# A change to a kernel

A Trainium2 kernel in Tile for eight cores. Each change is traced through the code before it is run; then its result is given, and at the end why.

## The inputs

From the reference program:

~~~python
kernel_name = 'mk_cond_resid_d2_seqx_r4_3ade89'
~~~

The reference program's inputs, by name, type and shape, before any split over the cores:

~~~text
x: bfloat16 [128, 64, 1024]
cond_128: bfloat16 [128, 128]
fside_S_0: bfloat16 [64]
L0_cond_weight: bfloat16 [64, 16, 9]
L0_cond_c_weight: bfloat16 [64, 128]
L1_cond_W0: bfloat16 [128, 128]
L1_cond_b0: bfloat16 [128]
L1_cond_W1: bfloat16 [128, 128]
L1_cond_b1: bfloat16 [128]
L1_cond_W2: bfloat16 [128, 8]
L1_cond_b2: bfloat16 [8]
L1_cond_weight: bfloat16 [8, 64, 64, 1]
L1_cond_bias_k: bfloat16 [8, 64]
~~~

## The kernel

This version passes the check below.

~~~python
import numpy as np
from concourse import mybir, bass
from concourse.libnrt import PhysicalAddress, get_dma_mask_from_physical, logical_to_physical_core_id
BF = mybir.dt.bfloat16
F32 = mybir.dt.float32
ALU = mybir.AluOpType
ACTF = mybir.ActivationFunctionType
NP = 8
GROUPS = [(0, 1), (1, 2), (2, 4), (4, 6), (6, 8)]
def input_shard_spec():
    m = ("core_a", "core_b", "hbm")
    return {"x": (m, None, None), "cond_128": (m, None)}
def _phys(lg, arm):
    return logical_to_physical_core_id(lg, arm.node_id_4, trn_type="TRN2")
def _nbits(m):
    return bin(m).count("1")
PIECES = [(0, u, u + 256) for u in range(0, 1024, 256)] + [(1, 0, 512), (1, 512, 1024)] + [(i, 0, 1024) for i in range(2, NP)]
SAME, CROSS = (1, 2, 3), (4, 5, 6, 7)
SEMS = (
    [(SAME, (k,)) for k in range(6)]
    + [(SAME, p) for p in ((6,), (8, 9), (10, 11))]
    + [((1,), (7,)), ((2, 3), (7,))]
    + [(CROSS, (k,)) for k in range(8)]
    + [(CROSS, (8, 9)), (CROSS, (10, 11))]
)
def _sem(r, k):
    return [r in q and k in p for q, p in SEMS].index(True)
def _store_order():
    items = []
    ready = {}
    link = 0.0
    for k, (i, u, v) in enumerate(PIECES):
        t = (8.4, 9.0, 10.95, 11.8, 12.85, 14.8)[k] if i < 2 else 11.6 + 3.18 * i
        items.append((t, (0,), k))
        before = link
        link = max(link, t + 0.5) + 4.86 * (v - u) / 1024
        direct = t + 1.55 + 0.6 * (v - u) / 1024
        lag = (1.0, 0.8) if i < 2 else (1.9, 1.9)
        ready[k] = {1: direct, 2: max(direct, before + lag[0]), 3: max(direct, before + lag[0])}
        ready[k].update((r, link + lag[1]) for r in CROSS)
    for q, p in SEMS:
        when = max(ready[k][r] for k in p for r in q)
        for k in p:
            i, u, v = PIECES[k]
            items += [(when, q, k)] if v - u < 1024 else [(when, (r,), k) for r in q]
    return [(q, k) for _, q, k in sorted(items, key=lambda it: it[0])]
def kernel(tc, ins, outs):
    nc = tc.nc
    out = outs[0]
    x = ins["x"]
    with (
        tc.sbuf_pool(name="const", bufs=1) as cp,
        tc.sbuf_pool(name="work", bufs=3) as wp,
        tc.psum_pool(name="pprep", bufs=2) as pprep,
        tc.psum_pool(name="pag", bufs=1) as pag,
        tc.psum_pool(name="pconv", bufs=5) as pconv,
    ):
        recv = [cp.tile([128, 7, 1024], BF, name=f"recv{i}") for i in range(NP)]
        res = [cp.tile([128, 1024], BF, name=f"res{i}") for i in range(NP)]
        xg = [cp.tile([128, 2 * (b - a), 1032], BF, name=f"xg{a}") for a, b in GROUPS]
        xt = [xg[g][:, 2 * (i - a) : 2 * (i - a) + 2] for i in range(NP) for g, (a, b) in enumerate(GROUPS) if a <= i < b]
        with tc.manual_schedule():
            pid = _compute(tc, nc, ins, x, cp, wp, pprep, pag, pconv, res, xg, xt)
        with tc.collective(replica_groups=[list(range(8))], shared_outs=[r[:] for r in recv], sems=len(SEMS)) as cc:
            for arm in tc.SwitchCoreId([mybir.EngineType.Pool]):
                lgc = arm.logical
                r = lgc % 8
                dst = _phys(lgc - r, arm)
                pa = PhysicalAddress.from_phys(dst)
                if r != 0:
                    mask = get_dma_mask_from_physical(arm.pa.phys, dst)
                    for k, (i, u, v) in enumerate(PIECES):
                        cc.remote_dma(
                            recv[i][:, r - 1, u:v], res[i][:, u:v], remote_sem=cc.sems[_sem(r, k)], pid=pa.pnc,
                            routing_id=pa.rid, dma_engine_mask=mask,
                        )
                else:
                    cc.wait_entry_barrier(synchronizes=[q[:] for q in recv])
                    for sem, (q, p) in zip(cc.sems, SEMS):
                        n = sum(_nbits(get_dma_mask_from_physical(_phys(lgc + rr, arm), arm.pa.phys)) for rr in q) * len(p)
                        cc.wait_inc(sem, n, acquire=[recv[PIECES[k][0]][:, q[0] - 1 : q[-1], PIECES[k][1] : PIECES[k][2]] for k in p])
        with tc.If(pid == 0):
            for q, k in _store_order():
                i, u, v = PIECES[k]
                dst = out.rearrange("(r n b) c l -> n (b c) r l", r=8, n=NP)[i]
                src = res[i][:, u:v].unsqueeze(1) if q[0] == 0 else recv[i][:, q[0] - 1 : q[-1], u:v]
                nc.sync.dma_start(out=dst[:, q[0] : q[-1] + 1, u:v], in_=src)
def _compute(tc, nc, ins, x, cp, wp, pprep, pag, pconv, res, xg, xt):
    c_sb = cp.tile([16, 128], BF, name="c_sb")
    nc.sync.dma_start(out=c_sb[:], in_=ins["cond_128"][:, :])
    w0 = cp.tile([128, 128], BF, name="w0")
    nc.sync.dma_start(out=w0[:], in_=ins["L1_cond_W0"][:, :])
    bc = cp.tile([128, 3], BF, name="bc")
    rows = cp.tile([1, 8], BF, name="rows")
    b2r = rows[:]
    nc.sync.dma_start(out=bc[:, 0:1], in_=ins["L1_cond_b0"][:].unsqueeze(1))
    w1 = cp.tile([128, 128], BF, name="w1")
    nc.sync.dma_start(out=w1[:], in_=ins["L1_cond_W1"][:, :])
    nc.sync.dma_start(out=bc[:, 1:2], in_=ins["L1_cond_b1"][:].unsqueeze(1))
    w2 = cp.tile([128, 8], BF, name="w2")
    nc.sync.dma_start(out=w2[:], in_=ins["L1_cond_W2"][:, :])
    def load_x(g, eng=nc.sync):
        a, b = GROUPS[g]
        eng.dma_start(out=xg[g][0:64, :, 4:1028], in_=x[2 * a : 2 * b].rearrange("b c l -> c b l"))
    load_x(0)
    warm = cp.tile([128, 128], BF, name="warm")
    nc.vector.memset(warm[:], 0.0)
    dmy = cp.tile([1, 8], F32, name="dmy")
    nc.vector.memset(dmy[:], 0.0)
    dmy2 = cp.tile([1, 8], F32, name="dmy2")
    nc.scalar.activation(dmy2[:], dmy[:], ACTF.Gelu)
    ones = cp.tile([1, 16], BF, name="ones")
    nc.vector.memset(ones[:], 1.0)
    ident = cp.tile([128, 128], BF, name="ident")
    nc.gpsimd.memset(ident[:], 0.0)
    nc.gpsimd.affine_select(
        out=ident[:], in_=ident[:], pattern=[[-1, 128]], compare_op=ALU.not_equal, fill=1.0, base=0, channel_multiplier=1
    )
    nc.gpsimd.dma_start(out=b2r, in_=ins["L1_cond_b2"][:].unsqueeze(0))
    wc = cp.tile([64, 144], BF, name="wc")
    nc.gpsimd.dma_start(out=wc[:], in_=ins["L0_cond_weight"][:, :, :].rearrange("o c k -> o (c k)"))
    for s in range(2):
        nc.gpsimd.dma_start(out=bc[64 * s : 64 * s + 64, 2:3], in_=ins["fside_S_0"][:].unsqueeze(1))
    bkl = cp.tile([128, 4], BF, name="bkl")
    nc.gpsimd.dma_start(out=bkl[:], in_=ins["L1_cond_bias_k"][:, :].rearrange("k (oh ol) -> (k oh) ol", ol=4))
    cw = cp.tile([64, 128], BF, name="cw")
    nc.sync.dma_start(out=cw[:], in_=ins["L0_cond_c_weight"][:, :])
    wk = cp.tile([128, 4, 64], BF, name="wk")
    nc.sync.dma_start(
        out=wk[:].rearrange("p a i -> p (a i)"),
        in_=ins["L1_cond_weight"][:, :, :, :].rearrange("k (oh ol) i u -> (k oh) (ol i u)", ol=4),
    )
    load_x(1)
    load_x(2)
    load_x(3)
    pid = nc.sync.partition_id()
    with tc.If(pid == 0):
        load_x(4)
    for g in range(len(GROUPS)):
        nc.vector.memset(xg[g][:, :, 0:4], 0.0)
        nc.vector.memset(xg[g][:, :, 1028:1032], 0.0)
    at = cp.tile([128, NP, 128], BF, name="at")
    nc.vector.memset(at[:], 0.0)
    wcm = cp.tile([128, 10, 4, 16], BF, name="wcm")
    nc.vector.memset(wcm[0:64], 0.0)
    def shift(i, eng, u=0, v=1031, ss=slice(0, 2)):
        eng.tensor_copy(xt[i][64:128, ss, u:v], xt[i][0:64, ss, u + 1 : v + 1])
    def ps(shape):
        return pprep.tile(shape, F32, tag="prep", name="prep")
    mm = nc.tensor.matmul
    wps = pconv.tile([128, 512], F32, name="cps")
    def warmup(n):
        for _ in range(n):
            mm(wps[:, 0:128], lhsT=warm[:], rhs=warm[:], start=True, stop=True)
    cT_p = ps([128, 16])
    cT = cp.tile([128, 16], BF, name="cT")
    h_p = ps([128, 16])
    h1 = cp.tile([128, 16], BF, name="h1")
    h2_p = ps([128, 16])
    h2 = cp.tile([128, 16], BF, name="h2")
    lg = ps([16, 8])
    warmup(15)
    mm(cT_p[:], lhsT=c_sb[:], rhs=ident[0:16, 0:16], start=True, stop=True)
    nc.vector.tensor_copy(cT[:], cT_p[:])
    gm = cp.tile([64, 4], F32, name="gm")
    m16 = cp.tile([128, 16], BF, name="m16")
    idh = cp.tile([128, 64], F32, name="idh")
    with nc.allow_low_precision("sums of zeros and a single one"):
        nc.vector.tensor_reduce(
            gm[:], ident[0:64, 0:64].rearrange("p (r c) -> p r c", r=4), axis=mybir.AxisListType.X, op=ALU.add
        )
        nc.vector.tensor_reduce(m16[:], ident[:].rearrange("p (k o) -> p o k", o=16), axis=mybir.AxisListType.X, op=ALU.add)
    nc.vector.tensor_tensor(idh[:], ident[:, 0:64], ident[:, 64:128], op=ALU.add)
    sel = cp.tile([16, 2, 64], F32, name="sel")
    even = cp.tile([16, 2], F32, name="even")
    psel = cp.tile([16, 8], F32, name="psel")
    nc.vector.tensor_reduce(even[:], ident[0:16, 0:16].rearrange("p (a s) -> p s a", s=2), axis=mybir.AxisListType.X, op=ALU.add)
    nc.vector.tensor_reduce(psel[:], ident[0:16, 0:16].rearrange("p (a s) -> p a s", s=2), axis=mybir.AxisListType.X, op=ALU.add)
    nc.vector.tensor_copy(sel[:], even[:].unsqueeze(2).to_broadcast([16, 2, 64]))
    warmup(4)
    mm(h_p[:], lhsT=w0[:], rhs=cT[:], start=True, stop=True)
    nc.scalar.activation(h1[:], h_p[:], ACTF.Gelu, bias=bc[:, 0:1])
    warmup(6)
    mm(h2_p[:], lhsT=w1[:], rhs=h1[:], start=True, stop=True)
    nc.scalar.activation(h2[:], h2_p[:], ACTF.Gelu, bias=bc[:, 1:2])
    warmup(5)
    mm(lg[:], lhsT=ones[:], rhs=b2r, start=True, stop=False)
    mm(lg[:], lhsT=h2[:], rhs=w2[:], start=False, stop=True)
    warmup(9)
    nm = cp.tile([16, 1], F32, name="nm")
    nc.vector.tensor_reduce(nm[:], lg[:], axis=mybir.AxisListType.X, op=ALU.max, negate=True)
    attr = cp.tile([16, 8, 16], BF, name="attr")
    se = cp.tile([16, 1], F32, name="se")
    nc.scalar.activation(attr[:], lg[:].unsqueeze(2).to_broadcast([16, 8, 16]), ACTF.Exp, bias=nm[:], accum_out=se[:])
    for h in range(2):
        q = slice(32 * h, 32 * h + 32)
        nc.vector.tensor_tensor(
            wcm[q, 0:9, 2 * h : 2 * h + 2].rearrange("p k r c -> p r c k"),
            wc[q].rearrange("p (c k) -> p c k", k=9).unsqueeze(1).to_broadcast([32, 2, 16, 9]),
            gm[q, 2 * h : 2 * h + 2].unsqueeze(2).unsqueeze(3).to_broadcast([32, 2, 16, 9]),
            op=ALU.mult,
        )
    cw_p = ps([128, 64])
    mm(cw_p[:], lhsT=cw[:], rhs=ident[0:64, 0:64], start=True, stop=True)
    cwT = cp.tile([128, 64], BF, name="cwT")
    nc.scalar.copy(cwT[:], cw_p[:])
    lw_p = ps([128, 5, 64])
    for a in range(5):
        mm(
            lw_p[:, a], lhsT=wcm[0:64, 2 * a : 2 * a + 2].rearrange("p k r c -> p (k r c)"), rhs=ident[0:64, 0:64], start=True,
            stop=(a != 2),
        )
        if a == 2:
            mm(lw_p[:, a], lhsT=ident[0:64, :], rhs=ident[0:64, 0:64], start=False, stop=True)
    lw = cp.tile([128, 5, 64], BF, name="lw")
    nc.scalar.copy(lw[:], lw_p[:])
    shift(0, nc.vector, 0, 264)
    shift(0, nc.gpsimd, 264, 1031, slice(1, 2))
    sed = cp.tile([16, 8], F32, name="sed")
    nc.vector.tensor_scalar(sed[:], psel[:], se[:], 1.0 / 16, op0=ALU.mult, op1=ALU.mult)
    nc.vector.tensor_copy(wcm[64:128], wcm[0:64])
    bkx = cp.tile([128, 16, 4], BF, name="bkx")
    nc.gpsimd.tensor_tensor(
        bkx[:], m16[:].unsqueeze(2).to_broadcast([128, 16, 4]), bkl[:].unsqueeze(1).to_broadcast([128, 16, 4]), op=ALU.mult
    )
    shift(1, nc.gpsimd, ss=slice(1, 2))
    ys = [None] * NP
    def evac(eng, o, p, b):
        if eng == "a":
            nc.scalar.activation(o, p, ACTF.Identity, bias=b)
        else:
            nc.vector.tensor_scalar(o, p, b, None, op0=ALU.add)
    cpss = {}
    def conv_mm(i, u, v, taps=range(5)):
        if (i, u) not in cpss:
            cpss[i, u] = pconv.tile([128, 512], F32, name="cps")
        cps = cpss[i, u]
        for a in taps:
            for s in range(2):
                mm(
                    cps[64 * s : 64 * s + 64, 0 : v - u], lhsT=lw[:, a] if i == 0 else lwf[i][:, a, 64 * s : 64 * s + 64], rhs=xt[i][:, s, u + 2 * a : v + 2 * a],
                    start=(a == 0), stop=(a == 4),
                )
    def conv_out(i, u, v, eng):
        if i == 0:
            if ys[i] is None:
                ys[i] = wp.tile([128, 1024], BF, name="y")
            evac(eng, ys[i][:, u:v], cpss[i, u][:, 0 : v - u], bias[:, i : i + 1])
        else:
            evac(eng, res[i][:, u:v], cpss[i, u][:, 0 : v - u], bias2[:, i : i + 1])
    lwf = {}
    bias2 = cp.tile([128, 8], F32, name="bias2")
    def fold_mm(i):
        f1 = ps([128, 4, 128])
        for a in range(4):
            mm(f1[:, a], lhsT=wcm[:, 2 * a : 2 * a + 2].rearrange("p k r c -> p (k r c)"), rhs=at[:, i], start=True, stop=True)
        f2 = ps([128, 129])
        mm(f2[:, 0:128], lhsT=wcm[:, 8:10].rearrange("p k r c -> p (k r c)"), rhs=at[:, i], start=True, stop=True)
        mm(f2[:, 128:129], lhsT=at[:, i], rhs=biasb[:, i : i + 1], start=True, stop=True)
        lwf[i] = wp.tile([128, 5, 128], BF, name="lwf")
        return f1, f2
    def fold_out(i, f):
        f1, f2 = f
        nc.scalar.copy(lwf[i][:, 0:4], f1[:])
        nc.vector.tensor_copy(lwf[i][:, 4], f2[:, 0:128])
        nc.vector.tensor_scalar(bias2[:, i : i + 1], f2[:, 128:129], aggb[:, i : i + 1], None, op0=ALU.add)
    def stage2(i, u, v, eng):
        ops_ = pconv.tile([128, 512], F32, name="cps")
        mm(ops_[:, 0 : v - u], lhsT=at[:, i], rhs=ys[i][:, u:v], start=True, stop=True)
        evac(eng, res[i][:, u:v], ops_[:, 0 : v - u], aggb[:, i : i + 1])
    NE = 2
    ag_p = []
    def make_R(lo, hi):
        n = 2 * (hi - lo)
        R = cp.tile([128, 16, n], BF, name=f"R{lo}")
        nc.vector.tensor_tensor(
            R[:], aT_p[:, 2 * lo : 2 * hi].unsqueeze(1).to_broadcast([128, 16, n]),
            m16[:].unsqueeze(2).to_broadcast([128, 16, n]), op=ALU.mult,
        )
        return R
    def agg_mm(R, p):
        v = R[:].rearrange("p o (a s) -> p s o a", s=2)
        for ol in range(4):
            for s in range(2):
                mm(p[64 * s : 64 * s + 64, ol], lhsT=wk[:, ol], rhs=v[:, s], start=True, stop=True)
        ag_p.append(p)
    def make_at(i):
        for s in range(2):
            q = slice(64 * s, 64 * s + 64)
            nc.vector.scalar_tensor_tensor(
                at[q, i, q].rearrange("p (h l) -> p l h", l=4), ag_p[i >= NE][q, :, :, i - NE * (i >= NE)], rse[q, i : i + 1],
                idh[q].rearrange("p (h l) -> p l h", l=4), op0=ALU.mult, op1=ALU.add,
            )
    aT_p = pconv.tile([128, 16], F32, tag="cps", name="aT_p")
    mm(aT_p[:], lhsT=attr[:].rearrange("p k o -> p (k o)"), rhs=ident[0:16, 0:16], start=True, stop=True)
    se_p = pconv.tile([128, 8], F32, tag="cps", name="se_p")
    mm(se_p[:], lhsT=sel[:].rearrange("p s i -> p (s i)"), rhs=sed[:], start=True, stop=True)
    R0 = make_R(0, NE)
    rse = cp.tile([128, 8], F32, name="rse")
    nc.vector.reciprocal(rse[:], se_p[:])
    shift(0, nc.vector, 264, 1031, slice(0, 1))
    attT = cp.tile([128, 16], BF, name="attT")
    nc.scalar.copy(attT[:], aT_p[:])
    agg_mm(R0, pconv.tile([128, 4, 16, NE], F32, tag="cps", name="ag0"))
    conv_mm(0, 0, 256, (0, 1))
    bi_p = pconv.tile([128, 8], F32, tag="cps", name="bi_p")
    cTs = cT[:].rearrange("p (a s) -> p s a", s=2)
    for s in range(2):
        mm(bi_p[64 * s : 64 * s + 64], lhsT=cwT[:], rhs=cTs[:, s], start=True, stop=True)
    bias = cp.tile([128, 8], F32, name="bias")
    nc.scalar.activation(bias[:], bi_p[:], ACTF.Identity, bias=bc[:, 2:3])
    conv_mm(0, 0, 256, (2, 3, 4))
    conv_out(0, 0, 256, "a")
    biasb = cp.tile([128, 8], BF, name="biasb")
    nc.scalar.copy(biasb[:], bias[:])
    make_at(0)
    ab_p = ps([128, 8])
    aTs = attT[:].rearrange("p (a s) -> p s a", s=2)
    for s in range(2):
        mm(ab_p[64 * s : 64 * s + 64], lhsT=bkx[:].rearrange("p a b -> p (a b)"), rhs=aTs[:, s], start=True, stop=True)
    aggb = cp.tile([128, 8], F32, name="aggb")
    nc.vector.tensor_tensor(aggb[:], ab_p[:], rse[:], op=ALU.mult)
    make_at(1)
    nc.vector.tensor_tensor(
        wcm[:, 4].rearrange("p r c -> p (r c)"), wcm[:, 4].rearrange("p r c -> p (r c)"), idh[:], op=ALU.add
    )
    conv_mm(0, 256, 512)
    conv_out(0, 256, 512, "v")
    stage2(0, 0, 256, "a")
    f = fold_mm(1)
    fold_out(1, f)
    stage2(0, 256, 512, "v")
    conv_mm(0, 512, 768)
    conv_out(0, 512, 768, "a")
    shift(1, nc.vector, ss=slice(0, 1))
    R2 = make_R(NE, NP)
    conv_mm(0, 768, 1024)
    stage2(0, 512, 768, "a")
    conv_out(0, 768, 1024, "v")
    conv_mm(1, 0, 512, (0, 1))
    agg_mm(R2, pag.tile([128, 4, 16, NP - NE], F32, name="ag1"))
    stage2(0, 768, 1024, "v")
    make_at(2)
    shift(2, nc.vector)
    conv_mm(1, 0, 512, (2, 3, 4))
    conv_out(1, 0, 512, "a")
    conv_mm(1, 512, 1024, (0, 1))
    f = fold_mm(2)
    fold_out(2, f)
    conv_mm(1, 512, 1024, (2, 3, 4))
    conv_out(1, 512, 1024, "v")
    with tc.If(pid != 0):
        gate = cp.tile([1, 16], BF, name="gate")
        nc.sync.dma_start(out=gate[:], in_=res[1][0:1, 512:528])
        load_x(4)
    for i in range(2, NP):
        conv_mm(i, 0, 512)
        conv_out(i, 0, 512, "a")
        if i + 1 < NP:
            make_at(i + 1)
            shift(i + 1, nc.vector)
            f = fold_mm(i + 1)
            fold_out(i + 1, f)
        conv_mm(i, 512, 1024)
        conv_out(i, 512, 1024, "v")
    return pid
~~~

## The check

Each version is built for the chip and then run in the instruction-level simulator with its race detector on. The run must end, and the outputs must be finite and agree with the reference within bounds. A version can fail by a data race, a semaphore race, a deadlock, NaN or inf, wrong values, a read of memory that it has not written, or a refusal by the build. The simulator fills memory that was never written with NaN and refuses most reads of bytes that still belong to an earlier tile. Tile gives a tile its slot at its first write; tiles of one tag take their slots in the order in which the code first writes them, while other ready work may be reordered; a deadlock over slots is found when the kernel is built.

## Change 1, to the kernel above

~~~diff
--- before.py
+++ after.py
@@ -90,7 +90,7 @@
     nc.sync.dma_start(out=c_sb[:], in_=ins["cond_128"][:, :])
     w0 = cp.tile([128, 128], BF, name="w0")
     nc.sync.dma_start(out=w0[:], in_=ins["L1_cond_W0"][:, :])
-    bc = cp.tile([128, 3], BF, name="bc")
+    bc = cp.tile([128, 2], BF, name="bc")
     rows = cp.tile([1, 8], BF, name="rows")
     b2r = rows[:]
     nc.sync.dma_start(out=bc[:, 0:1], in_=ins["L1_cond_b0"][:].unsqueeze(1))
@@ -102,7 +102,20 @@
     def load_x(g, eng=nc.sync):
         a, b = GROUPS[g]
         eng.dma_start(out=xg[g][0:64, :, 4:1028], in_=x[2 * a : 2 * b].rearrange("b c l -> c b l"))
-    load_x(0)
+    def load_wide(u, v):
+        src = x[0:2, :, u:v].rearrange("b c l -> c b l")
+        src = bass.AP(tensor=src.tensor, offset=src.offset, ap=[[1, 2]] + [list(d) for d in src.ap])
+        nc.sync.dma_start(out=xg[0][:, :, 4 + u : 4 + v], in_=src)
+    load_wide(0, 264)
+    load_wide(264, 520)
+    wk = cp.tile([128, 4, 64], BF, name="wk")
+    nc.sync.dma_start(
+        out=wk[:].rearrange("p a i -> p (a i)"),
+        in_=ins["L1_cond_weight"][:, :, :, :].rearrange("k (oh ol) i u -> (k oh) (ol i u)", ol=4),
+    )
+    bkl = cp.tile([128, 4], BF, name="bkl")
+    nc.sync.dma_start(out=bkl[:], in_=ins["L1_cond_bias_k"][:, :].rearrange("k (oh ol) -> (k oh) ol", ol=4))
+    nc.sync.dma_start(out=xg[0][0:64, :, 524:1028], in_=x[0:2, :, 520:1024].rearrange("b c l -> c b l"))
     warm = cp.tile([128, 128], BF, name="warm")
     nc.vector.memset(warm[:], 0.0)
     dmy = cp.tile([1, 8], F32, name="dmy")
@@ -112,24 +125,16 @@
     ones = cp.tile([1, 16], BF, name="ones")
     nc.vector.memset(ones[:], 1.0)
     ident = cp.tile([128, 128], BF, name="ident")
-    nc.gpsimd.memset(ident[:], 0.0)
     nc.gpsimd.affine_select(
-        out=ident[:], in_=ident[:], pattern=[[-1, 128]], compare_op=ALU.not_equal, fill=1.0, base=0, channel_multiplier=1
+        out=ident[:], in_=warm[:], pattern=[[-1, 128]], compare_op=ALU.not_equal, fill=1.0, base=0, channel_multiplier=1
     )
     nc.gpsimd.dma_start(out=b2r, in_=ins["L1_cond_b2"][:].unsqueeze(0))
     wc = cp.tile([64, 144], BF, name="wc")
     nc.gpsimd.dma_start(out=wc[:], in_=ins["L0_cond_weight"][:, :, :].rearrange("o c k -> o (c k)"))
-    for s in range(2):
-        nc.gpsimd.dma_start(out=bc[64 * s : 64 * s + 64, 2:3], in_=ins["fside_S_0"][:].unsqueeze(1))
-    bkl = cp.tile([128, 4], BF, name="bkl")
-    nc.gpsimd.dma_start(out=bkl[:], in_=ins["L1_cond_bias_k"][:, :].rearrange("k (oh ol) -> (k oh) ol", ol=4))
     cw = cp.tile([64, 128], BF, name="cw")
-    nc.sync.dma_start(out=cw[:], in_=ins["L0_cond_c_weight"][:, :])
-    wk = cp.tile([128, 4, 64], BF, name="wk")
-    nc.sync.dma_start(
-        out=wk[:].rearrange("p a i -> p (a i)"),
-        in_=ins["L1_cond_weight"][:, :, :, :].rearrange("k (oh ol) i u -> (k oh) (ol i u)", ol=4),
-    )
+    nc.gpsimd.dma_start(out=cw[:], in_=ins["L0_cond_c_weight"][:, :])
+    fsr = cp.tile([1, 64], BF, name="fsr")
+    nc.gpsimd.dma_start(out=fsr[:], in_=ins["fside_S_0"][:].unsqueeze(0))
     load_x(1)
     load_x(2)
     load_x(3)
@@ -162,12 +167,12 @@
     warmup(15)
     mm(cT_p[:], lhsT=c_sb[:], rhs=ident[0:16, 0:16], start=True, stop=True)
     nc.vector.tensor_copy(cT[:], cT_p[:])
-    gm = cp.tile([64, 4], F32, name="gm")
+    gm = cp.tile([128, 4], F32, name="gm")
     m16 = cp.tile([128, 16], BF, name="m16")
     idh = cp.tile([128, 64], F32, name="idh")
     with nc.allow_low_precision("sums of zeros and a single one"):
         nc.vector.tensor_reduce(
-            gm[:], ident[0:64, 0:64].rearrange("p (r c) -> p r c", r=4), axis=mybir.AxisListType.X, op=ALU.add
+            gm[:], ident[:].rearrange("p (h r c) -> p r h c", h=2, r=4), axis=mybir.AxisListType.XY, op=ALU.add
         )
         nc.vector.tensor_reduce(m16[:], ident[:].rearrange("p (k o) -> p o k", o=16), axis=mybir.AxisListType.X, op=ALU.add)
     nc.vector.tensor_tensor(idh[:], ident[:, 0:64], ident[:, 64:128], op=ALU.add)
@@ -186,43 +191,55 @@
     warmup(5)
     mm(lg[:], lhsT=ones[:], rhs=b2r, start=True, stop=False)
     mm(lg[:], lhsT=h2[:], rhs=w2[:], start=False, stop=True)
-    warmup(9)
+    lw_p = ps([128, 5, 64])
+    taps = wc[:].rearrange("o (c k) -> o k c", k=9)
+    for a in range(5):
+        two = taps[:, 2 * a : 2 * a + 2] if a < 4 else taps[:, 8:9].to_broadcast([64, 2, 16])
+        mm(
+            lw_p[:, a], lhsT=two.unsqueeze(2).to_broadcast([64, 2, 4, 16]), rhs=ident[0:64, 0:64], start=True, stop=(a != 2),
+        )
+        if a == 2:
+            mm(lw_p[:, a], lhsT=ident[0:64, :], rhs=ident[0:64, 0:64], start=False, stop=True)
+    lw = cp.tile([128, 5, 64], BF, name="lw")
+    def mask_lw(lo, hi):
+        nc.vector.tensor_tensor(
+            lw[:, lo:hi].rearrange("p a (r o) -> p a r o", r=4), lw_p[:, lo:hi].rearrange("p a (r o) -> p a r o", r=4),
+            gm[:].unsqueeze(1).unsqueeze(3).to_broadcast([128, hi - lo, 4, 16]), op=ALU.mult,
+        )
     nm = cp.tile([16, 1], F32, name="nm")
     nc.vector.tensor_reduce(nm[:], lg[:], axis=mybir.AxisListType.X, op=ALU.max, negate=True)
+    nmh = cp.tile([16, 1], F32, name="nmh")
+    nc.vector.tensor_scalar(nmh[:], nm[:], 0.5, None, op0=ALU.mult)
+    th = cp.tile([16, 8], F32, name="th")
+    nc.scalar.activation(th[:], lg[:], ACTF.Tanh, bias=nmh[:], scale=0.5)
+    mask_lw(0, 2)
+    nc.vector.tensor_copy(xg[0][64:128, :, 3:4], xg[0][0:64, :, 4:5])
+    den = cp.tile([16, 8], F32, name="den")
+    nc.vector.tensor_scalar(den[:], th[:], -1.0, 1.0, op0=ALU.mult, op1=ALU.add)
+    rden = cp.tile([16, 8], F32, name="rden")
+    nc.vector.reciprocal(rden[:], den[:])
     attr = cp.tile([16, 8, 16], BF, name="attr")
     se = cp.tile([16, 1], F32, name="se")
-    nc.scalar.activation(attr[:], lg[:].unsqueeze(2).to_broadcast([16, 8, 16]), ACTF.Exp, bias=nm[:], accum_out=se[:])
+    nc.vector.scalar_tensor_tensor(
+        attr[:], th[:].unsqueeze(2).to_broadcast([16, 8, 16]), 1.0, rden[:].unsqueeze(2).to_broadcast([16, 8, 16]),
+        op0=ALU.add, op1=ALU.mult, accum_out=se[:],
+    )
+    sed = cp.tile([16, 8], F32, name="sed")
+    nc.vector.tensor_scalar(sed[:], psel[:], se[:], 1.0 / 16, op0=ALU.mult, op1=ALU.mult)
+    mask_lw(2, 5)
     for h in range(2):
         q = slice(32 * h, 32 * h + 32)
-        nc.vector.tensor_tensor(
+        nc.gpsimd.tensor_tensor(
             wcm[q, 0:9, 2 * h : 2 * h + 2].rearrange("p k r c -> p r c k"),
             wc[q].rearrange("p (c k) -> p c k", k=9).unsqueeze(1).to_broadcast([32, 2, 16, 9]),
             gm[q, 2 * h : 2 * h + 2].unsqueeze(2).unsqueeze(3).to_broadcast([32, 2, 16, 9]),
             op=ALU.mult,
         )
-    cw_p = ps([128, 64])
-    mm(cw_p[:], lhsT=cw[:], rhs=ident[0:64, 0:64], start=True, stop=True)
-    cwT = cp.tile([128, 64], BF, name="cwT")
-    nc.scalar.copy(cwT[:], cw_p[:])
-    lw_p = ps([128, 5, 64])
-    for a in range(5):
-        mm(
-            lw_p[:, a], lhsT=wcm[0:64, 2 * a : 2 * a + 2].rearrange("p k r c -> p (k r c)"), rhs=ident[0:64, 0:64], start=True,
-            stop=(a != 2),
-        )
-        if a == 2:
-            mm(lw_p[:, a], lhsT=ident[0:64, :], rhs=ident[0:64, 0:64], start=False, stop=True)
-    lw = cp.tile([128, 5, 64], BF, name="lw")
-    nc.scalar.copy(lw[:], lw_p[:])
-    shift(0, nc.vector, 0, 264)
-    shift(0, nc.gpsimd, 264, 1031, slice(1, 2))
-    sed = cp.tile([16, 8], F32, name="sed")
-    nc.vector.tensor_scalar(sed[:], psel[:], se[:], 1.0 / 16, op0=ALU.mult, op1=ALU.mult)
-    nc.vector.tensor_copy(wcm[64:128], wcm[0:64])
     bkx = cp.tile([128, 16, 4], BF, name="bkx")
     nc.gpsimd.tensor_tensor(
         bkx[:], m16[:].unsqueeze(2).to_broadcast([128, 16, 4]), bkl[:].unsqueeze(1).to_broadcast([128, 16, 4]), op=ALU.mult
     )
+    shift(0, nc.gpsimd, 524, 1031, slice(1, 2))
     shift(1, nc.gpsimd, ss=slice(1, 2))
     ys = [None] * NP
     def evac(eng, o, p, b):
@@ -237,9 +254,10 @@
         cps = cpss[i, u]
         for a in taps:
             for s in range(2):
+                k = 64 if i == 0 and a == 4 else 128
                 mm(
-                    cps[64 * s : 64 * s + 64, 0 : v - u], lhsT=lw[:, a] if i == 0 else lwf[i][:, a, 64 * s : 64 * s + 64], rhs=xt[i][:, s, u + 2 * a : v + 2 * a],
-                    start=(a == 0), stop=(a == 4),
+                    cps[64 * s : 64 * s + 64, 0 : v - u], lhsT=lw[0:k, a] if i == 0 else lwf[i][:, a, 64 * s : 64 * s + 64],
+                    rhs=xt[i][0:k, s, u + 2 * a : v + 2 * a], start=(a == 0), stop=(a == 4),
                 )
     def conv_out(i, u, v, eng):
         if i == 0:
@@ -291,26 +309,31 @@
                 at[q, i, q].rearrange("p (h l) -> p l h", l=4), ag_p[i >= NE][q, :, :, i - NE * (i >= NE)], rse[q, i : i + 1],
                 idh[q].rearrange("p (h l) -> p l h", l=4), op0=ALU.mult, op1=ALU.add,
             )
+    conv_mm(0, 0, 256, (0, 1))
     aT_p = pconv.tile([128, 16], F32, tag="cps", name="aT_p")
     mm(aT_p[:], lhsT=attr[:].rearrange("p k o -> p (k o)"), rhs=ident[0:16, 0:16], start=True, stop=True)
+    cw_p = ps([128, 64])
+    mm(cw_p[:], lhsT=cw[:], rhs=ident[0:64, 0:64], start=True, stop=True)
+    cwT = cp.tile([128, 64], BF, name="cwT")
+    nc.scalar.copy(cwT[:], cw_p[:])
     se_p = pconv.tile([128, 8], F32, tag="cps", name="se_p")
     mm(se_p[:], lhsT=sel[:].rearrange("p s i -> p (s i)"), rhs=sed[:], start=True, stop=True)
+    bi_p = pconv.tile([128, 8], F32, tag="cps", name="bi_p")
+    cTs = cT[:].rearrange("p (a s) -> p s a", s=2)
+    for s in range(2):
+        mm(bi_p[64 * s : 64 * s + 64], lhsT=cwT[:], rhs=cTs[:, s], start=True, stop=False)
+        mm(bi_p[64 * s : 64 * s + 64], lhsT=fsr[:], rhs=ones[:, 0:8], start=False, stop=True)
+    conv_mm(0, 0, 256, (2, 3, 4))
     R0 = make_R(0, NE)
     rse = cp.tile([128, 8], F32, name="rse")
     nc.vector.reciprocal(rse[:], se_p[:])
-    shift(0, nc.vector, 264, 1031, slice(0, 1))
+    agg_mm(R0, pconv.tile([128, 4, 16, NE], F32, tag="cps", name="ag0"))
+    bias = cp.tile([128, 8], F32, name="bias")
+    nc.scalar.copy(bias[:], bi_p[:])
+    nc.vector.tensor_copy(wcm[64:128], wcm[0:64])
+    conv_out(0, 0, 256, "a")
     attT = cp.tile([128, 16], BF, name="attT")
     nc.scalar.copy(attT[:], aT_p[:])
-    agg_mm(R0, pconv.tile([128, 4, 16, NE], F32, tag="cps", name="ag0"))
-    conv_mm(0, 0, 256, (0, 1))
-    bi_p = pconv.tile([128, 8], F32, tag="cps", name="bi_p")
-    cTs = cT[:].rearrange("p (a s) -> p s a", s=2)
-    for s in range(2):
-        mm(bi_p[64 * s : 64 * s + 64], lhsT=cwT[:], rhs=cTs[:, s], start=True, stop=True)
-    bias = cp.tile([128, 8], F32, name="bias")
-    nc.scalar.activation(bias[:], bi_p[:], ACTF.Identity, bias=bc[:, 2:3])
-    conv_mm(0, 0, 256, (2, 3, 4))
-    conv_out(0, 0, 256, "a")
     biasb = cp.tile([128, 8], BF, name="biasb")
     nc.scalar.copy(biasb[:], bias[:])
     make_at(0)
@@ -324,6 +347,7 @@
     nc.vector.tensor_tensor(
         wcm[:, 4].rearrange("p r c -> p (r c)"), wcm[:, 4].rearrange("p r c -> p (r c)"), idh[:], op=ALU.add
     )
+    shift(0, nc.vector, 524, 1031, slice(0, 1))
     conv_mm(0, 256, 512)
     conv_out(0, 256, 512, "v")
     stage2(0, 0, 256, "a")
~~~

### Trace

1. The hunks, in order.
- `bc` shrinks to two columns.
- `load_x(0)` becomes two `load_wide` DMAs, which fill all 128 partitions of `xg[0]`, plus one 64-partition load. `wk` moves up on the sync queue, and `bkl` moves there from the gpsimd queue.
- `ident` is selected from `warm`. `cw` moves to the gpsimd queue, and a new `fsr` [1,64] replaces the third column of `bc`.
- `gm` grows to 128 partitions.
- `lw_p` is now made from `wc` by broadcast and masked by `mask_lw`. Exp becomes Tanh plus vector work. The `wcm` fill moves to gpsimd.
- The `shift(0, ...)` ranges change. Tap pair 4 of piece 0 uses K=64.
- The `cps`-tag order changes, and `bi_p` gains a K=1 matmul.
- `wcm[64:128]` is copied later, and the vector shift of piece 0 moves.

2. Does `load_wide` put the right bytes in the upper half? Its source dims are `[1,2]`, c of 64, b of 2, and l. Partition 64+c, column 4+j therefore gets x[b,c,j+1]. `shift` gives upper column t = lower column t+1, and lower column 5+j holds x[j+1], so the two agree. The first call fills columns 4..267 and the second 268..523. The last upper element is x[520], inside the row of 1024. Source overlap is harmless: the Trainium skill says that a DMA source may repeat elements.

3. Is that DMA accepted? The destination is [128,2,264] and the source [2,64,2,264], with equal counts of 67584. The destination keeps partitions in dim 0, so the skill's warning on later dims stepping partitions does not touch it. The printed lines do not show whether the builder demands equal ranks, so this stays a residual risk.

4. Who writes the rest of upper `xg[0]`?
- Columns 0..2 come from the memset of `0:4`.
- Column 3 comes from that memset and then `xg[0][64:128, :, 3:4]` from lower column 4, later on vector.
- Columns 524..1030 come from `shift`: s=1 on gpsimd and s=0 on vector.
- Column 1031 comes from the memset of `1028:1032`.
No column is left unwritten.

5. Do the conv reads find them written first?
- Piece u=0: taps 0..3 read columns 0..261 on 128 partitions, and tap 4 reads 8..263 with k=64.
- Piece u=256: taps 0..3 read 256..517, below 524, and tap 4 reads lower 264..519.
- Piece u=512 first touches column 524 upper, and both shifts precede it in code order.
- Piece u=768: tap 4 reads lower 776..1031, where the tail is memset.
All are tracked tile accesses and the order closes them.

6. Is dropping the upper half for tap 4 right? Formerly `wcm[:, 9]` was zero, so `lw[64:128, 4]` was zero. Now the upper half holds a repeat of tap 8, but `lw[0:k, a]` with k=64 never reads it. Same sum. A K=64 matmul adding after K=128 ones stays within one accumulation group: the bits are those of the bank and column, and matmuls land in issue order.

7. Are the new lhsT values right? Column (k,r,c) of the broadcast gives lw_p[(k r c), o] = w[o,c,k] for all r. `gm[p, r']` sums `ident` over h and c, so it is 1 where (p%64)//16 == r'. Masking by `gm` on (r', o) leaves r = o//16, exactly the old `wcm` structure. The added identity at a=2 sits at p=o, so the mask keeps it. For a=4 the 8:9 slice broadcasts over two. The operand has three free dims, 2x4x16 with step 0 in the middle, which fits the ISA's 4-D layout. The old stationary operands flattened; whether the builder wants a flat one is not shown. `mask_lw` has one PSUM input and one SBUF input, legal on vector.

8. Does the softmax still hold? With y=(l-m)/2, th=tanh(y), and (1+th)/(1-th)=exp(l-m). `nm` is -m, halved to `nmh`, with scale 0.5. Since y<=0, `den` lies in [1,2], so no division by zero. `attr` is (th+1)*rden. `se` is meant to be the sum of 128 values, 16 times the true sum, and `1.0 / 16` remains. This needs `accum_out` of `scalar_tensor_tensor` to add. The Trainium skill speaks of an accumulator output but does not say which reduction this op picks, so a small risk of wrong values remains.

9. Does any `prep` tile wait forever? First writes run cT_p, h_p, h2_p, lg, lw_p, cw_p, ab_p, then f1 and f2 of each `fold_mm`, with two slots. No later reader blocks them.

10. And the `cps` tag, five slots? Order: wps, cps(0,0), aT_p, se_p, bi_p, then ag0. ag0 takes the slot of wps, whose last writer is `warmup(5)`. cps(0,256) can take se_p's, freed by `rse`, bi_p's or cps(0,0)'s. aT_p is held until `make_R(NE, NP)`, but the other four slots turn over through readers written earlier: bias, `conv_out`, `make_at(1)`. The tile allocates from a free pool, so aT_p does not stop the line.

11. Is each moved read after its writer? `wcm[0:64]`: vector memset, then gpsimd fills, then the vector copy to `64:128`, then the `idh` add, then `fold_mm(1)`. `bkl` and `wk` are still loaded before `bkx` and `agg_mm`. `cw` is loaded before `cw_p`. `attT` is written before `ab_p`. `warm` is memset before `affine_select` and the warmups. No line still reads `bc[:, 2:3]`.

12. Is `bi_p` right? For each s the group starts with cwT (K=128) and ends with `fsr` times ones (K=1), adding fside_S[o] over 8 columns. The halves lie in different quadrants, and the zero region is per bank and quadrant, so the second start does not clear the first.

13. Do cross-engine orders hold? gpsimd touches no PSUM: `wcm`, `wc`, `gm`, `bkx` and the shifts are all SBUF. Reads of lw_p and lg by vector and scalar are ordered by Tile per bank. The old `lw_p` matmuls waited on `wcm`, which the new ones do not read.

14. Forecast: no certain fault appears. The riskiest new access is the wide DMA into `xg[0]`, closed by its matching offsets and full column coverage. Open points are the builder's view of the unequal DMA ranks and the multi-dim lhsT, and the accumulator's reduction. A pass is the likeliest outcome.

Verdict before the run: it passes the check (chance of passing: 77 in 100).

### Result

The version was refused by the build.

~~~text
AssertionError: matmul: the stationary operand (lhsT) lowers to [[144, 64], [1, 2], [0, 4], [9, 16]], which must be a [K, M] pattern with exactly one free dimension (got 4 dims including the partition dim); slice or rearrange lhsT so its free dims merge (the compiler back end: "RHS AP can only have one free dimension")
~~~

## Trying a fix

The message refuses the stationary operand of the new `lw_p` matmuls. `taps` views `wc` as o, k, c; for `a < 4`, `two` takes two taps, and `unsqueeze(2).to_broadcast([64, 2, 4, 16])` adds the repeat. This gives partitions [144, 64], taps [1, 2], a zero step [0, 4] and channels [9, 16]. Three free steps cannot merge into one, although `lhsT` must have exactly one. Step 7 left this open. The same line fails for `a == 4`. A repair can store the 128 columns side by side in k, r, c order before the matmul. A small copy of `wc` does that, keeps `mask_lw`, and leaves the `wcm` fill off this path. Slices of 16 columns would not do, since output partitions start at multiples of 32.

~~~diff
--- before.py
+++ after.py
@@ -194,8 +194,11 @@
     lw_p = ps([128, 5, 64])
     taps = wc[:].rearrange("o (c k) -> o k c", k=9)
+    wrep = cp.tile([64, 10, 4, 16], BF, name="wrep")
+    nc.vector.memset(wrep[:, 9], 0.0)
+    nc.vector.tensor_copy(wrep[:, 0:9], taps.unsqueeze(2).to_broadcast([64, 9, 4, 16]))
     for a in range(5):
-        two = taps[:, 2 * a : 2 * a + 2] if a < 4 else taps[:, 8:9].to_broadcast([64, 2, 16])
         mm(
-            lw_p[:, a], lhsT=two.unsqueeze(2).to_broadcast([64, 2, 4, 16]), rhs=ident[0:64, 0:64], start=True, stop=(a != 2),
+            lw_p[:, a], lhsT=wrep[:, 2 * a : 2 * a + 2].rearrange("p k r c -> p (k r c)"), rhs=ident[0:64, 0:64], start=True,
+            stop=(a != 2),
         )
         if a == 2:
~~~

Each slice of `wrep` is 128 adjacent elements, so `lhsT` merges to one free dimension for all five matmuls. The copy has a partition dimension and three free ones, as the `wcm` fill has. Tap slot 9 is zero, so nothing unwritten is read. `wrep` adds 1280 bytes per partition and no PSUM slot. The remaining risk lies in lines the build had not reached: the `accum_out` of `scalar_tensor_tensor`, the K=1 matmul, and the values from the wide load. Chance of passing: 80 in 100.

The patched version was refused by the build.

~~~text
ValueError: Unable to balance aps with more than 3 dims for APs xg0_125 and x with shapes [128, 2, 1, 264] and [2, 64, 2, 264]; aps [[2064, 128], [1032, 2], [1, 1], [1, 264]] and [[1, 2], [1024, 64], [65536, 2], [1, 264]]
Generated at kernel.py:108
ant_traceback:   File "test.py", line 543, in test_kernel
_ret = kernel(tc, ins, outs)
File "kernel.py", line 63, in kernel
pid = _compute(tc, nc, ins, x, cp, wp, pprep, pag, pconv, res, xg, xt)
File "kernel.py", line 109, in _compute
load_wide(0, 264)
File "kernel.py", line 108, in load_wide
nc.sync.dma_start(out=xg[0][:, :, 4 + u : 4 + v], in_=src)
I-144:  SP DMACopy out=[sym_ap(xg0_125)] in=[sym_ap(x)] queue=qSPDynamicHW mode=Copy oob_is_err=True cce_op=AluOpType.bypass single_packet=False ant_dge_precooked=False  update:S[DMAHW6_88]+=16 layer=timed_kernel
~~~

### A second try, on top of the first

The first fault is gone: no `lhsT` is refused. A second one, which it hid, now shows: the first build traced past `load_wide` to the `lw_p` matmuls, so this refusal comes in a later stage. In `load_wide(0, 264)` the source has four dims, [1, 2], [1024, 64], [65536, 2], [1, 264], for half, channel, sample and column. The destination has [2064, 128], [1032, 2] and 264 columns. With the prepended `[1, 2]` the source has four dims that do not merge, against a limit of three. A repair needs three dims per DMA. One DMA per half of partitions supplies them, its source shifted by `s`. One per sample would also have three. `load_wide(264, 520)` has the same slip.

~~~diff
--- before.py
+++ after.py
@@ -104,7 +104,8 @@
         eng.dma_start(out=xg[g][0:64, :, 4:1028], in_=x[2 * a : 2 * b].rearrange("b c l -> c b l"))
     def load_wide(u, v):
-        src = x[0:2, :, u:v].rearrange("b c l -> c b l")
-        src = bass.AP(tensor=src.tensor, offset=src.offset, ap=[[1, 2]] + [list(d) for d in src.ap])
-        nc.sync.dma_start(out=xg[0][:, :, 4 + u : 4 + v], in_=src)
+        for s in range(2):
+            nc.sync.dma_start(
+                out=xg[0][64 * s : 64 * s + 64, :, 4 + u : 4 + v], in_=x[0:2, :, u + s : v + s].rearrange("b c l -> c b l")
+            )
     load_wide(0, 264)
     load_wide(264, 520)
~~~

Each DMA now pairs [64, 2, 264] or [64, 2, 256] with a source of the same shape, the form `load_x` uses. Upper column 4+j still receives x[j+1], and the last source column is 520, inside the row. There are four DMAs in place of two, with disjoint destinations. The risk left is in what has not yet run: the sum in `accum_out`, the tanh form against the bounds, and slot or race findings after scheduling. Chance of passing: 80 in 100.

The patched version passed the check.

The run confirms that the build takes the dense `wrep` and the per-half loads and that the outputs pass; the patched version was not run on a chip. The patch cures both refusals for the check. It gives up the single DMA over 128 partitions: each `load_wide` call now issues two. It also adds a vector copy ahead of the `lw_p` matmuls. The second run tested the DMA hunk only together with the first.

## Why change 1 failed

Two free dims of an access pattern, both with counts above 1, merge only if the outer step equals the inner step times its count. For r over c that product is 9 × 16 = 144, but a broadcast r steps 0; for k over r it would be 0, but k steps 1. The rule that a stationary operand has one free dimension is the message's own. Before the change `wcm` stored the layout densely, so `"p k r c -> p (k r c)"` merged to a single step of 1.

The second rule comes from the second message: the build balances the two sides of a DMA and takes no more than three dims on a side. Equal element counts do not satisfy it. Before the change `load_x(0)` protected `xg[0]`: it wrote 64 partitions, with channel, sample and column on both sides, and `shift` made the upper half on chip.

On a chip. The build refuses this version, so no program exists and nothing reaches a chip.

The trace in hindsight. Step 7 went wrong. It counted "three free dims, 2x4x16 with step 0 in the middle" correctly, then accepted them because a general operand "fits the ISA's 4-D layout". The Trainium skill gives that layout for operands in general; the message is narrower for the stationary one. Step 14 kept the point open and still forecast a pass.

The printed code offered a sign: the author flattened the multi-dim stationary views, as in `attr[:].rearrange("p k o -> p (k o)")` and `bkx[:].rearrange("p a b -> p (a b)")`, while the moving `v[:, s]` was left unflattened.

Step 3 saw the shapes of the wide DMA and asked about ranks, but tested only the equal element counts and that the destination as written keeps its partitions in dim 0. Step 14 rightly called that DMA the riskiest access, then called it closed by its offsets and column coverage, which say nothing of how the two sides balance. Its fault stayed hidden behind the matmul's, because the balancing is refused later than the `lhsT` check. The forecast of the first try repeated the miss: it doubted only the values of the wide load.

To carry over. When a change feeds a matmul's `lhsT` a strided or broadcast view, write out its [step, count] pairs and check that all free dims merge into one; a step of 0 next to a dim of non-zero step, both with counts above 1, prevents that. For a new DMA, merge the dims of each side where they can merge and count them: more than three on a side are refused, even where the element counts agree.
